# A change to a kernel

A Trainium2 kernel in Tile for eight cores. Each change is traced through the code before it is run; then its result is given, and at the end why.

## The inputs

From the reference program:

~~~python
kernel_name = 'mk_cond_resid_d2_seqx_r4_4d42ba'
~~~

The reference program's inputs, by name, type and shape, before any split over the cores:

~~~text
x: bfloat16 [32, 256, 256]
cond_1024: bfloat16 [32, 256]
L0_cond_base_up: bfloat16 [256, 256]
L0_cond_base_down: bfloat16 [256, 256]
L0_cond_ln_gamma: bfloat16 [256]
L0_cond_ln_beta: bfloat16 [256]
L0_cond_W1: bfloat16 [256, 256]
L0_cond_bias1: bfloat16 [256]
L0_cond_W2: bfloat16 [256, 8192]
L0_cond_bias2: bfloat16 [8192]
L1_cond_W: bfloat16 [256, 512]
L1_cond_b: bfloat16 [256]
L1_cond_alpha: bfloat16 [256]
~~~

## The kernel

This version passes the check below.

~~~python
import concourse.bass as bass
import concourse.tile as tile
from concourse import mybir
from concourse.masks import make_identity
from concourse.kernels.custom_comms.mesh import tile_mesh_allgather_device, tile_mesh_alltoall_device
from concourse.libnrt import PhysicalAddress, get_dma_mask_from_physical
from concourse.replica_groups import logical_to_physical_core_id
BF = mybir.dt.bfloat16
F32 = mybir.dt.float32
ACT = mybir.ActivationFunctionType
ALU = mybir.AluOpType
AX = mybir.AxisListType
CORES = ("core_a", "core_b", "hbm")
GROUP = [list(range(8))]
ALSO = {"j": "J", "l": "K", "P": "p", "E": "e", "M": "m", "R": "w", "c": "O", "C": "Q", "t": "r"}
ORDER = (
    "v-G1V-G0g1u-g0m1f1M0Z-s1B1Y-X-J1f0G2x1K1s0G3y1g2a1J0b1g3m2h1K0B0g1x0M3f2m1a0y0q1s2f1b0j2B2g0K2x2s1M0y2a2f3r1j1"
    "h0P1b2s3x1K1q0g2J3y1a1f0m2E1b1x3s0h2q2g1l3r0P0J0B3f2y3a3K0m1s2b3x0h1p2g3q1y0r2J2f1a0m3b0K2s1x2r1h3p1g0y2q3a2J1"
    "f3m0b2e0E2r3s3l1h0x1g2q0J3y1f0a1p3m2s0b1x3h2K3g1q2P0a3J0e1f2y3h1K0s2r0m1b3E3x0r2g3q1y0a0f1J2h3m3s1P2K2q3x2b0f3"
    "J1r1e0a2g0y2K1s3P1E2b2m0h0x1g2q0r3y1f0J3a1h2m2E1s0b1P3q2x3g1r0f2l3J0h1m1y3p0s2q1a3x0f1K0r2b3e3J2o1i1g3y0p2a0m3"
    "O1Q1b0e0h3g0x2S1h0K2q3m0a2f3y2q0f0E2b2s3o0i0R0P3g2j3t3h2O0Q0K3m2x3L1q2S0y3f2a3L2R2E3b3o2i2g3c2C2h3m3S2k2q3f3R1"
    "L0o3i3w3L3c3C3k3S3k1k0"
)
TOL_Z, TOL_MIN, TOL_MAX = 2.0 ** -10, 2.0 ** -6, 2.0 ** -4
SECANT = 0.85
def input_shard_spec():
    return {
        "x": (CORES, None, None),
        "L0_cond_W2": (None, CORES),
        "L0_cond_bias2": (CORES,),
    }
def kernel(tc, ins, outs):
    nc = tc.nc
    out = outs[0]
    pid = nc.sync.partition_id()
    from contextlib import ExitStack
    with ExitStack() as es:
        sb = es.enter_context(tc.sbuf_pool(name="sb", bufs=1))
        wk = es.enter_context(tc.sbuf_pool(name="wk", bufs=6))
        def tl(shape, dt, name):
            return sb.tile(shape, dt, name=name)
        def load(eng, name, shape, src, dt=BF):
            t = tl(shape, dt, name)
            eng.dma_start(out=t[:], in_=src)
            return t
        ident = tl([128, 128], BF, "ident")
        make_identity(nc, ident[:])
        mask = tl([32, 4], F32, "mask")
        warm = tl([1, 8], F32, "warm")
        nc.vector.memset(warm[:], 0.0)
        onerow = tl([1, 256], BF, "onerow")
        nc.vector.memset(onerow[:], 1.0)
        mhalf = tl([32, 1], F32, "mhalf")
        nc.vector.memset(mhalf[:], -0.5)
        hT = tl([128, 2, 32], BF, "hT")
        wsh = tl([128, 8, 32], BF, "wsh")
        wall = tl([128, 8, 32], BF, "wall")
        a1T = tl([32, 256], BF, "a1T")
        b2T = tl([32, 256], BF, "b2T")
        xT = tl([128, 2, 1024], BF, "xT")
        whT = tl([128, 2, 256], BF, "whT")
        wzT = tl([128, 2, 256], BF, "wzT")
        wuT = tl([128, 2, 256], BF, "wuT")
        leak = tl([128, 2], F32, "leak")
        nleak = tl([128, 2], F32, "nleak")
        leak0 = tl([128, 2], F32, "leak0")
        nleak0 = tl([128, 2], F32, "nleak0")
        dleak = tl([128, 2, 128], BF, "dleak")
        midT = tl([128, 2, 1024], BF, "midT")
        um = tl([32, 4, 256], BF, "um")
        vm = tl([32, 4, 256], BF, "vm")
        zT = tl([128, 4, 2, 256], BF, "zT")
        ident2 = tl([128, 128], BF, "ident2")
        nident = tl([128, 128], BF, "nident")
        H = [tl([128, 2, 258], BF, f"H{b}") for b in range(4)]
        psum = es.enter_context(tc.psum_pool(name="psum", bufs=4))
        def bank_a(shape, dt=F32):
            return psum.tile(shape, dt, name="A")
        def bank_b(shape, dt=F32):
            return psum.tile(shape, dt, name="B")
        def mm(*a, **k):
            nc.tensor.matmul(*a, skip_group_check=True, **k)
        def gate_z(p, b):
            for k in range(2):
                for o in range(2):
                    mm(p[:, o, :], wzT[:, k, o * 128:(o + 1) * 128], zT[:, b, k, :], start=o == 0 and k == 0, stop=o == 1 and k == 1)
        def gate_bias(p):
            for o in range(2):
                mm(p[:, o, :], brow[:, o * 128:(o + 1) * 128], onerow[:], start=False, stop=o == 1)
        EN = mybir.EngineType
        with tc.manual_schedule(engines={EN.PE, EN.SP, EN.Activation, EN.DVE, EN.Pool}):
            cond = load(nc.sync, "cond", [32, 256], ins["cond_1024"][:, :])
            vec = tl([128, 3, 2], BF, "vec")
            gam, bet, bi1 = (ins[k].rearrange("(p k) -> p k", k=2) for k in ("L0_cond_ln_gamma", "L0_cond_ln_beta", "L0_cond_bias1"))
            nc.sync.dma_start(out=vec[:, 0, :], in_=gam)
            nc.sync.dma_start(out=vec[:, 1, :], in_=bet)
            nc.sync.dma_start(out=vec[:, 2, :], in_=bi1)
            w1 = load(nc.sync, "w1", [128, 2, 256], ins["L0_cond_W1"].rearrange("(p k) i -> p k i", k=2))
            xt = tl([128, 8, 256], BF, "xt")
            xv = ins["x"].rearrange("b (h p) d -> p (b h) d", p=128)
            w2 = load(nc.sync, "w2", [128, 2, 1024], ins["L0_cond_W2"].rearrange("(p k) i -> p k i", k=2))
            nc.sync.dma_start(out=xt[:, 0:4, :], in_=xv[:, 0:4, :])
            bias2 = load(nc.sync, "bias2", [128, 8], ins["L0_cond_bias2"].rearrange("(p r) -> p r", r=8))
            wd = load(nc.sync, "wd", [128, 2, 256], ins["L0_cond_base_down"].rearrange("(k p) i -> p k i", p=128))
            wl = load(nc.sync, "wl", [128, 2, 512], ins["L1_cond_W"].rearrange("(k p) i -> p k i", p=128))
            h0 = load(nc.sync, "h0", [4, 256], ins["cond_1024"][bass.ds(pid * 4, 4), :])
            nc.sync.dma_start(out=xt[:, 4:8, :], in_=xv[:, 4:8, :])
            nc.scalar.activation(warm[:], warm[:], ACT.Gelu)
            zero = tl([128, 512], BF, "zero")
            nc.vector.memset(zero[:], 0.0)
            def keep_busy(n):
                t = bank_b([128, 512])
                for i in range(n):
                    nc.tensor.matmul(t[:], zero[:, 0:128], zero[:], start=True, stop=True)
            keep_busy(7)
            def tr(dst, srcs, eng):
                n = len(srcs) * 128
                t = bank_b([128, n], BF)
                for j, s in enumerate(srcs):
                    nc.tensor.transpose(t[:, j * 128:(j + 1) * 128], s, ident[:])
                eng(dst, t[:])
            vcopy, scopy = nc.vector.tensor_copy, nc.scalar.copy
            def x_pair(j):
                cs = slice(j * 512, (j + 1) * 512)
                for k in range(2):
                    tr(xT[:, k, cs], [xt[:, j * 4 + n, k * 128:(k + 1) * 128] for n in range(4)], (vcopy, scopy)[k])
            mid = {}
            def mid_base(j, l):
                mid[j, l] = bank_a([128, 512])
                for k in range(2):
                    mm(mid[j, l][:], wd[:, k, l * 128:(l + 1) * 128], xT[:, k, j * 512:(j + 1) * 512], start=k == 0, stop=False)
            def mid_end(j, l):
                mm(mid[j, l][:], b2T[:, l * 128:(l + 1) * 128], pair(um, j), start=False, stop=True)
                nc.scalar.activation(midT[:, l, j * 512:(j + 1) * 512], mid[j, l][:], ACT.Gelu)
            stat = wk.tile([32, 6], F32, name="stat")
            nc.vector.bn_stats(stat[:], cond[:])
            mv = wk.tile([32, 2], F32, name="mv")
            nc.vector.bn_aggr(mv[:], stat[:])
            vpe = wk.tile([32, 1], F32, name="vpe")
            nc.vector.tensor_scalar(vpe[:], mv[:, 1:2], 1e-5, None, op0=ALU.add)
            rstd = wk.tile([32, 1], F32, name="rstd")
            nc.gpsimd.tensor_tensor(rstd[:], vpe[:], mhalf[:], op=ALU.pow)
            nc.gpsimd.memset(mask[:], 1.0)
            nc.gpsimd.affine_select(out=mask[:], in_=mask[:], compare_op=ALU.is_ge, fill=0.0, base=0,
                                    pattern=[[-8, 4]], channel_multiplier=1)
            nc.gpsimd.affine_select(out=mask[:], in_=mask[:], compare_op=ALU.is_ge, fill=0.0, base=7,
                                    pattern=[[8, 4]], channel_multiplier=-1)
            for b in range(4):
                nc.gpsimd.memset(H[b][:], 0.0)
            cn = wk.tile([32, 256], BF, name="cn")
            nc.vector.tensor_scalar(cn[:], cond[:], mv[:, 0:1], rstd[:], op0=ALU.subtract, op1=ALU.mult)
            vecf = tl([128, 3, 2], F32, "vecf")
            nc.vector.tensor_copy(vecf[:, 0:2, :], vec[:, 0:2, :])
            cT = wk.tile([128, 2, 32], BF, name="cT")
            t = bank_b([128, 2, 32], BF)
            for k in range(2):
                nc.tensor.transpose(t[:, k, :], cn[:, k::2], ident[0:32, 0:32])
            keep_busy(1)
            for k in range(2):
                nc.vector.tensor_scalar(cT[:, k, :], t[:, k, :], vecf[:, 0, k:k + 1], vecf[:, 1, k:k + 1], op0=ALU.mult, op1=ALU.add)
            nc.vector.tensor_copy(vecf[:, 2, :], vec[:, 2, :])
            for i in range(2):
                t = bank_b([128, 32])
                for k in range(2):
                    nc.tensor.matmul(t[:], w1[:, k, i::2], cT[:, k, :], start=k == 0, stop=k == 1)
                nc.scalar.activation(hT[:, i, :], t[:], ACT.Gelu, bias=vecf[:, 2, i:i + 1])
            keep_busy(2)
            t = bank_b([128, 8, 32])
            w2v = w2[:].rearrange("p k (d r) -> p k d r", r=8)
            for r in range(8):
                for k in range(2):
                    nc.tensor.matmul(t[:, r, :], w2v[:, k, :, r], hT[:, k, :], start=k == 0, stop=k == 1)
            nc.vector.tensor_tensor(
                wsh[:].rearrange("p s (b r) -> p (s b) r", r=8), t[:].rearrange("p r b -> p b r"),
                bias2[:].unsqueeze(1).to_broadcast([128, 32, 8]), op=ALU.add)
            tile_mesh_alltoall_device(tc, wall[:], wsh[:], replica_groups=GROUP)
            nc.vector.tensor_scalar(ident2[:], ident[:], 2.0, None, op0=ALU.mult)
            nc.vector.tensor_scalar(nident[:], ident[:], -1.0, None, op0=ALU.mult)
            def rows(dst, s):
                t = bank_b([32, 256], BF)
                for k in range(2):
                    nc.tensor.transpose(t[:, k * 128:(k + 1) * 128], wall[:, 2 * s + k, :], ident[:])
                nc.vector.tensor_copy(dst[:], t[:])
            def low_rank_mm(s, src, j):
                ts = []
                for b in (2 * j, 2 * j + 1):
                    t = bank_b([32, 256])
                    for k in range(2):
                        nc.tensor.matmul(t[:], wall[:, 2 * s + k, :], src[:, k, b * 256:(b + 1) * 256], start=k == 0, stop=k == 1)
                    ts.append(t)
                return ts
            def low_rank_out(dst, ts, j, split):
                for q, t in enumerate(ts):
                    b = 2 * j + q
                    if split and q:
                        nc.scalar.activation(dst[:, b, :], t[:], ACT.Copy, scale=mask[:, b:b + 1])
                    else:
                        nc.vector.tensor_scalar(dst[:, b, :], t[:], mask[:, b:b + 1], None, op0=ALU.mult)
            def low_rank(dst, s, src, j, split):
                low_rank_out(dst, low_rank_mm(s, src, j), j, split)
            def pair(v, j):
                return v[:, 2 * j:2 * j + 2, :].rearrange("p b t -> p (b t)")
            def z_base(j, bank, split):
                cs = slice(j * 512, (j + 1) * 512)
                zp = []
                for l in range(2):
                    t = bank([128, 2, 256])
                    tf = t[:].rearrange("p b t -> p (b t)")
                    for k in range(2):
                        nc.tensor.matmul(tf, wuT[:, k, l * 128:(l + 1) * 128], midT[:, k, cs], start=k == 0, stop=False)
                    if l and split:
                        nc.tensor.matmul(tf, ident2[:], xT[:, l, cs], start=False, stop=False)
                    zp.append((t, tf))
                return zp
            def z_end(j, zp):
                for l in range(2):
                    nc.tensor.matmul(zp[l][1], a1T[:, l * 128:(l + 1) * 128], pair(vm, j), start=False, stop=True)
            def z_add(j, zp, l):
                nc.vector.scalar_tensor_tensor(zT[:, 2 * j:2 * j + 2, l, :], xT[:, l, j * 512:(j + 1) * 512].rearrange("p (b t) -> p b t", b=2),
                                               2.0, zp[l][0][:], op0=ALU.mult, op1=ALU.add)
            def z_copy(j, zp, l):
                nc.scalar.copy(zT[:, 2 * j:2 * j + 2, l, :], zp[l][0][:])
            x_pair(0)
            wu = load(nc.scalar, "wu", [128, 2, 256], ins["L0_cond_base_up"].rearrange("(k p) i -> p k i", p=128))
            alpha = load(nc.scalar, "alpha", [128, 2], ins["L1_cond_alpha"].rearrange("(k p) -> p k", p=128))
            brow = load(nc.scalar, "brow", [1, 256], ins["L1_cond_b"][:].unsqueeze(0))
            tr(wzT[:].rearrange("p k o -> p (k o)"), [wl[:, o, 256 + k * 128:256 + (k + 1) * 128] for k in range(2) for o in range(2)], vcopy)
            tr(whT[:].rearrange("p k o -> p (k o)"), [wl[:, o, k * 128:(k + 1) * 128] for k in range(2) for o in range(2)], scopy)
            mid_base(0, 0)
            mid_base(0, 1)
            x_pair(1)
            rows(b2T, 3)
            low_rank(um, 2, xT, 0, True)
            low_rank(um, 2, xT, 1, False)
            mid_end(0, 0)
            mid_end(0, 1)
            tr(wuT[:].rearrange("p k o -> p (k o)"), [wu[:, o, k * 128:(k + 1) * 128] for k in range(2) for o in range(2)], vcopy)
            mid_base(1, 0)
            mid_base(1, 1)
            mid_end(1, 0)
            mid_end(1, 1)
            rows(a1T, 0)
            low_rank(vm, 1, midT, 0, False)
            t = bank_b([128, 2, 4], BF)
            for k in range(2):
                nc.tensor.transpose(t[:, k, :], h0[:, k * 128:(k + 1) * 128], ident[0:4, 0:4])
            for b in range(4):
                nc.vector.tensor_copy(H[b][:, :, 1:2], t[:, :, b:b + 1])
            nc.gpsimd.tensor_scalar(leak[:], alpha[:], -1.0, 1.0, op0=ALU.mult, op1=ALU.add)
            nc.gpsimd.tensor_scalar(nleak[:], leak[:], -1.0, None, op0=ALU.mult)
            nc.gpsimd.tensor_scalar(leak0[:], leak[:], SECANT, None, op0=ALU.mult)
            nc.gpsimd.tensor_scalar(nleak0[:], leak[:], -SECANT, None, op0=ALU.mult)
            for k in range(2):
                nc.gpsimd.tensor_scalar(dleak[:, k, :], ident[:], leak[:, k:k + 1], None, op0=ALU.mult)
            z0 = z_base(0, bank_a, True)
            z_end(0, z0)
            z_add(0, z0, 0)
            nc.scalar.activation(warm[:], warm[:], ACT.Sigmoid)
            z_copy(0, z0, 1)
        obs = [tl([128, 512], BF, f"ob{b}") for b in range(4)]
        evs = [tl([128, 8, 512], BF, f"ev{b}") for b in range(4)]
        flag = tl([128, 4], BF, "flag")
        lim = tl([128, 4], F32, "lim")
        size = tl([128, 4], F32, "size")
        big = tl([128, 4], F32, "big")
        flags = tl([128, 8, 4], BF, "flags")
        ov = out.rearrange("(r b) (h p) d -> b p r h d", r=8, p=128)
        def flat(t):
            return t.rearrange("p k t -> p (k t)")
        if True:
            def gate_add(b, d):
                for k in range(2):
                    for o in range(2):
                        mm(P[b][:, o, 1:256], whT[:, k, o * 128:(o + 1) * 128], d[k], start=False, stop=o == 1 and k == 1)
            def evaluate(b, h, f=None):
                g = wk.tile([128, 2, 256], BF, name="g")
                nc.scalar.activation(g[:], P[b][:], ACT.Sigmoid)
                gz = wk.tile([128, 2, 256], BF, name="gz")
                nc.vector.tensor_tensor(gz[:], g[:], zT[:, b, :, :], op=ALU.mult)
                q = bank_b([128, 2, 256])
                for k in range(2):
                    mm(q[:, k, :], dleak[:, k, :], h[:, k, 1:257], start=k == 0, stop=False)
                mm(flat(q[:]), ident[:], flat(gz[:]), start=False, stop=True)
                if f is None:
                    f = wk.tile([128, 2, 256], BF, name="f")
                    f = f[:]
                nc.scalar.activation(f, q[:], ACT.Tanh)
                return f
            def residual(h, f):
                r = bank_b([128, 2, 256])
                mm(r[:], nident[:], h[:, :, 2:258], start=True, stop=False)
                mm(r[:], ident[:], f, start=False, stop=True)
                return r
            def newton(b, f, first=False):
                sq = wk.tile([128, 2, 256], BF, name="sq")
                nc.scalar.activation(sq[:], f, ACT.Square)
                J = wk.tile([128, 2, 256], BF, name="J")
                lk, nlk = (leak0, nleak0) if first else (leak, nleak)
                for k in range(2):
                    nc.gpsimd.tensor_scalar(J[:, k, :], sq[:, k, :], nlk[:, k:k + 1], lk[:, k:k + 1], op0=ALU.mult, op1=ALU.add)
                if first:
                    for k in range(2):
                        nc.vector.tensor_tensor_scan(H[b][:, k, 2:258], J[:, k, :], f[:, k, :], 0.0, op0=ALU.mult, op1=ALU.add)
                    return [H[b][:, k, 2:257] for k in range(2)]
                r = residual(H[b], f)
                d = wk.tile([128, 2, 256], BF, name="d")
                for k in range(2):
                    nc.vector.tensor_tensor_scan(d[:, k, :], J[:, k, :], r[:, k, :], 0.0, op0=ALU.mult, op1=ALU.add)
                nc.vector.tensor_tensor(H[b][:, :, 2:258], H[b][:, :, 2:258], d[:], op=ALU.add)
                return [d[:, k, 0:255] for k in range(2)]
            def rows_out(b, h, f):
                o_ps = bank_b([128, 256])
                for k in range(2):
                    mm(o_ps[:, k * 128:(k + 1) * 128], zT[:, b, k, h * 128:(h + 1) * 128], ident[:], start=k == 0, stop=False)
                for k in range(2):
                    mm(o_ps[:, k * 128:(k + 1) * 128], f(k, slice(h * 128, (h + 1) * 128)), ident[:], start=False, stop=k == 1)
                return o_ps
            def mean_abs(b):
                junk = wk.tile([128, 2, 256], BF, name="junk")
                nc.scalar.activation(junk[:], zT[:, b, :, :], ACT.Abs, accum_out=size[:, b:b + 1])
            def limits():
                nc.gpsimd.tensor_scalar(lim[:], size[:], TOL_Z / 512, TOL_MAX, op0=ALU.mult, op1=ALU.min)
                nc.gpsimd.tensor_scalar(lim[:], lim[:], TOL_MIN, None, op0=ALU.max)
            def peak_abs(b, r):
                nc.vector.tensor_reduce(big[:, b:b + 1], flat(r[:]), axis=AX.X, op=ALU.max, apply_absolute_value=True)
            def excess():
                nc.vector.tensor_tensor(flag[:], big[:], lim[:], op=ALU.subtract)
            def peak(b, h, f):
                r = wk.tile([128, 2, 256], BF, name="r")
                nc.vector.tensor_tensor(r[:], f, h[:, :, 2:258], op=ALU.subtract)
                peak_abs(b, r)
            def send(cc, b, n):
                for arm in tc.SwitchCoreId([mybir.EngineType.Pool, mybir.EngineType.SP], n=256):
                    me = arm.logical
                    rank = me % 8
                    node = arm.node_id_4
                    root = logical_to_physical_core_id(me - rank, node)
                    rpa = PhysicalAddress.from_phys(root, node_id=node)
                    if rank:
                        mask = get_dma_mask_from_physical(int(arm) % 128, root)
                        for h in range(2):
                            cs = slice(h * 256, (h + 1) * 256)
                            cc.remote_dma(evs[b][:, rank, cs], obs[b][:, cs], remote_sem=cc.sems[2 * b + h],
                                          pid=rpa.pnc, routing_id=rpa.rid, dma_engine_mask=mask)
                    else:
                        n_inc = sum(bin(get_dma_mask_from_physical(logical_to_physical_core_id(me + r, node), root)).count("1")
                                    for r in range(1, 8))
                        if n == 0:
                            cc.wait_entry_barrier(synchronizes=[e[:] for e in evs])
                        nc.sync.dma_start(out=ov[b, :, 0, :, :], in_=obs[b][:].rearrange("p (h d) -> p h d", h=2))
                        for h in range(2):
                            cs = slice(h * 256, (h + 1) * 256)
                            cc.wait_inc(cc.sems[2 * b + h], n_inc, acquire=[evs[b][:, :, cs]])
                            for r in (slice(1, 5), slice(5, 8)):
                                nc.sync.dma_start(out=ov[b, :, r, h, :], in_=evs[b][:, r, cs])
            first_it = dict(a=1, b=1, h=1, q=1, r=1, p=1, e=1, o=4, i=4, O=4, Q=4, S=4, w=4, k=4)
            count = {"S": 0}
            V = {}
            P = {}
            def new(name, b, it):
                t = V[name, b, it] = wk.tile([128, 2, 256], BF, name=name)
                return t
            def delta(b, it, k):
                if it == 0:
                    return H[b][:, k, 1:257]
                return V["d", b, it][:, k, 0:255]
            def step(kind, c):
                if c == "-":
                    if kind == "v":
                        V["v1"] = low_rank_mm(1, midT, 1)
                    elif kind == "u":
                        V["z1"] = z_base(1, bank_b, True)
                    elif kind == "V":
                        low_rank_out(vm, V["v1"], 1, False)
                    elif kind == "Z":
                        z_end(1, V["z1"])
                    elif kind == "Y":
                        z_add(1, V["z1"], 0)
                    else:
                        z_copy(1, V["z1"], 1)
                    return
                b = int(c)
                kind, moved = ALSO.get(kind, kind), kind in ALSO
                it = count[kind, b] = count.get((kind, b), first_it.get(kind, 0) - 1) + 1
                if kind == "B":
                    gate_bias(P[b])
                elif kind == "G":
                    P[b] = bank_a([128, 2, 256])
                    gate_z(P[b], b)
                elif kind in "ab":
                    k = "ab".index(kind)
                    for o in range(2):
                        mm(P[b][:, o, it > 1:256], whT[:, k, o * 128:(o + 1) * 128], delta(b, it - 1, k), start=False, stop=o == 1 and k == 1)
                elif kind == "g":
                    nc.scalar.activation(new("g", b, it)[:], P[b][:], ACT.Sigmoid)
                elif kind == "m":
                    (nc.gpsimd if moved else nc.vector).tensor_tensor(new("gz", b, it)[:], V["g", b, it][:], zT[:, b, :, :], op=ALU.mult)
                elif kind == "h":
                    q = V["q", b, it] = bank_b([128, 2, 256])
                    for k in range(2):
                        mm(q[:, k, :], dleak[:, k, :], H[b][:, k, 1:257], start=k == 0, stop=False)
                elif kind == "q":
                    mm(flat(V["q", b, it][:]), ident[:], flat(V["gz", b, it][:]), start=False, stop=True)
                elif kind == "f":
                    f = V["f", b, it] = new("f", b, it)[:]
                    nc.scalar.activation(f, V["q" if it else "gz", b, it][:], ACT.Tanh)
                elif kind == "s":
                    nc.scalar.activation(new("sq", b, it)[:], V["f", b, it], ACT.Square)
                elif kind in "JK":
                    J = new("J", b, it) if kind == "J" else V["J", b, it]
                    k = "JK".index(kind)
                    lk, nlk = (leak0, nleak0) if it == 0 else (leak, nleak)
                    (nc.vector if moved else nc.gpsimd).tensor_scalar(J[:, k, :], V["sq", b, it][:, k, :], nlk[:, k:k + 1], lk[:, k:k + 1], op0=ALU.mult, op1=ALU.add)
                elif kind == "r" and moved:
                    r = V["r0", b, it] = wk.tile([128, 256], BF, name="r0")
                    nc.vector.tensor_tensor(r[:], V["f", b, it][:, 0, :], H[b][:, 0, 2:258], op=ALU.subtract)
                elif kind == "r":
                    r = V["r0", b, it] = bank_b([128, 256])
                    mm(r[:], nident[:], H[b][:, 0, 2:258], start=True, stop=False)
                    mm(r[:], ident[:], V["f", b, it][:, 0, :], start=False, stop=True)
                elif kind == "p":
                    r = V["r1", b, it] = wk.tile([128, 256], BF, name="r1")
                    (nc.vector if moved else nc.gpsimd).tensor_tensor(r[:], V["f", b, it][:, 1, :], H[b][:, 1, 2:258], op=ALU.subtract)
                elif kind in "xy":
                    k = "xy".index(kind)
                    if it == 0:
                        nc.vector.tensor_tensor_scan(H[b][:, k, 2:258], V["J", b, it][:, k, :], V["f", b, it][:, k, :], 0.0, op0=ALU.mult, op1=ALU.add)
                    else:
                        if ("d", b, it) not in V:
                            new("d", b, it)
                        nc.vector.tensor_tensor_scan(V["d", b, it][:, k, :], V["J", b, it][:, k, :], V[f"r{k}", b, it][:], 0.0, op0=ALU.mult, op1=ALU.add)
                elif kind == "e":
                    (nc.gpsimd if moved else nc.vector).tensor_tensor(H[b][:, :, 2:258], H[b][:, :, 2:258], V["d", b, it][:], op=ALU.add)
                elif kind in "oi":
                    V[kind, b] = rows_out(b, "oi".index(kind), lambda k, sl: V["f", b, it][:, k, sl])
                elif kind in "OQ":
                    h = "OQ".index(kind)
                    (nc.vector.tensor_copy if moved else nc.scalar.copy)(obs[b][:, h * 256:(h + 1) * 256], V["oi"[h], b][:])
                elif kind == "S":
                    send(cc, b, count["S"])
                    count["S"] += 1
                elif kind == "w":
                    (nc.vector if moved else nc.gpsimd).tensor_tensor(new("w", b, it)[:], V["f", b, it], H[b][:, :, 2:258], op=ALU.subtract)
                elif kind == "k":
                    peak_abs(b, V["w", b, it])
                elif kind == "L":
                    mean_abs(b)
            with tc.collective(replica_groups=GROUP, shared_outs=[e[:] for e in evs] + [flags[:]], sems=9) as cc:
                with tc.manual_schedule(engines={EN.PE, EN.Activation, EN.DVE, EN.Pool}):
                    for i in range(0, len(ORDER), 2):
                        step(ORDER[i], ORDER[i + 1])
                    limits()
                    excess()
                cc.remote_dma_broadcast_einops(flags[:], flag[:], remote_sem=cc.sems[8], repeat="R p f -> S p R f")
                cc.wait_inc(cc.sems[8], 16, acquire=[flags[:]])
            def over(src, name):
                m = wk.tile([128, 1], BF, name=name + "m")
                nc.vector.tensor_reduce(m[:], src, axis=AX.X, op=ALU.max)
                t = bank_b([1, 128], BF)
                nc.tensor.transpose(t[:], m[:], ident[:])
                bad = wk.tile([1, 128], F32, name=name + "b")
                nc.vector.tensor_scalar(bad[:], t[:], 0.0, None, op0=ALU.is_le)
                v = wk.tile([1, 1], mybir.dt.int32, name=name)
                nc.vector.tensor_reduce(v[:], bad[:], axis=AX.X, op=ALU.min)
                return nc.values_load(v[:], min_val=0, max_val=1)
            with tc.If(over(flags[:].rearrange("p r f -> p (r f)"), "any") < 1):
                with tc.For_i(0, 8, 1):
                    for b in range(4):
                        gate_add(b, newton(b, evaluate(b, H[b])))
                for b in range(4):
                    peak(b, H[b], evaluate(b, H[b]))
                excess()
                with tc.If(over(flag[:], "own") < 1):
                    hs = tl([128, 2, 4], BF, "hs")
                    for b in range(4):
                        nc.vector.tensor_copy(hs[:, :, b:b + 1], H[b][:, :, 1:2])
                    with tc.For_i(0, 256, 1) as t:
                        p = bank_b([128, 2, 4])
                        for o in range(2):
                            os_ = slice(o * 128, (o + 1) * 128)
                            nc.tensor.matmul(p[:, o, :], brow[:, os_], onerow[:, 0:4], start=True, stop=False)
                            for k in range(2):
                                nc.tensor.matmul(p[:, o, :], whT[:, k, os_], hs[:, k, :], start=False, stop=False)
                            for k in range(2):
                                nc.tensor.matmul(p[:, o, :], wzT[:, k, os_], zT[:, :, k, bass.ds(t, 1)].rearrange("p b o -> p (b o)"), start=False, stop=k == 1)
                        g = wk.tile([128, 2, 4], F32, name="gs")
                        u = wk.tile([128, 2, 4], F32, name="us")
                        for o in range(2):
                            nc.scalar.activation(g[:, o, :], p[:, o, :], ACT.Sigmoid)
                            nc.vector.tensor_tensor(g[:, o, :], g[:, o, :], zT[:, :, o, bass.ds(t, 1)].rearrange("p b o -> p (b o)"), op=ALU.mult)
                            nc.vector.tensor_scalar(u[:, o, :], hs[:, o, :], leak[:, o:o + 1], None, op0=ALU.mult)
                        nc.vector.tensor_tensor(u[:], u[:], g[:], op=ALU.add)
                        nc.scalar.activation(hs[:], u[:], ACT.Tanh)
                        for b in range(4):
                            nc.vector.tensor_copy(H[b][:, :, bass.ds(t + 2, 1)], hs[:, :, b:b + 1])
                for b in range(4):
                    for h in range(2):
                        o_ps = rows_out(b, h, lambda k, sl: H[b][:, k, slice(sl.start + 2, sl.stop + 2)])
                        nc.scalar.copy(obs[b][:, h * 256:(h + 1) * 256], o_ps[:])
                    tile_mesh_allgather_device(tc, evs[b][:], obs[b][:], "R P F -> S P R F", replica_groups=GROUP)
                    for h in range(2):
                        nc.sync.dma_start(out=ov[b, :, :, h, :], in_=evs[b][:, :, h * 256:(h + 1) * 256])
~~~

## The check

Each version is built for the chip and then run in the instruction-level simulator with its race detector on. The run must end, and the outputs must be finite and agree with the reference within bounds. A version can fail by a data race, a semaphore race, a deadlock, NaN or inf, wrong values, a read of memory that it has not written, or a refusal by the build. The simulator fills memory that was never written with NaN and refuses most reads of bytes that still belong to an earlier tile. Tile gives a tile its slot at its first write; tiles of one tag take their slots in the order in which the code first writes them, while other ready work may be reordered; a deadlock over slots is found when the kernel is built.

## Change 1, to the kernel above

~~~diff
--- before.py
+++ after.py
@@ -14,12 +14,12 @@
 GROUP = [list(range(8))]
 ALSO = {"j": "J", "l": "K", "P": "p", "E": "e", "M": "m", "R": "w", "c": "O", "C": "Q", "t": "r"}
 ORDER = (
-    "v-G1V-G0g1u-g0m1f1M0Z-s1B1Y-X-J1f0G2x1K1s0G3y1g2a1J0b1g3m2h1K0B0g1x0M3f2m1a0y0q1s2f1b0j2B2g0K2x2s1M0y2a2f3r1j1"
-    "h0P1b2s3x1K1q0g2J3y1a1f0m2E1b1x3s0h2q2g1l3r0P0J0B3f2y3a3K0m1s2b3x0h1p2g3q1y0r2J2f1a0m3b0K2s1x2r1h3p1g0y2q3a2J1"
-    "f3m0b2e0E2r3s3l1h0x1g2q0J3y1f0a1p3m2s0b1x3h2K3g1q2P0a3J0e1f2y3h1K0s2r0m1b3E3x0r2g3q1y0a0f1J2h3m3s1P2K2q3x2b0f3"
-    "J1r1e0a2g0y2K1s3P1E2b2m0h0x1g2q0r3y1f0J3a1h2m2E1s0b1P3q2x3g1r0f2l3J0h1m1y3p0s2q1a3x0f1K0r2b3e3J2o1i1g3y0p2a0m3"
-    "O1Q1b0e0h3g0x2S1h0K2q3m0a2f3y2q0f0E2b2s3o0i0R0P3g2j3t3h2O0Q0K3m2x3L1q2S0y3f2a3L2R2E3b3o2i2g3c2C2h3m3S2k2q3f3R1"
-    "L0o3i3w3L3c3C3k3S3k1k0"
+    "v-G1V-G0g1u-W-D-g0m1f1M0Z-s1B1Y-X-J1f0G3x1K1s0G2y1g3a1j0b1g2K0m3B0g1x0M2f3m1a0y0B3s3f2b0j3h0K3g0x3h1q1s2y3a3f1"
+    "B2J2m0b3P1s1q0K2x2r1g3J1y2a2f0K1m3b2s0x1h3p0q3g2y1r0J0f3a1m2b1E1x0s3h2q2g1l0r3P3J3f2y0h1a0K3m1s2b0x3q1g0J2e0a3"
+    "f1y3r2K2s1x2E3b3h0j1g3r1m0P2K1q0x1h3p1f0y2a1a2s0p0y1b2m3g2E1b1e2q3g1j0r0m2f3K0m1h1x0s3p3q1r3y0f1h2J3q2a0P1s1K3"
+    "x3b0E0g0j1a3y3r1f2m0b3E3s2l1h0x1q0g3r2y1f0J2a1h3m3p2s0b1e1q3g1x2K2h1f3r0J0m1y2s3q1K0a2P0f1b2x0E2r3g2i1y0o1p3a0"
+    "j3O1m2b0Q1h2e0S1g0q2x3h0K3f2m0a3y3s2q0P2f0E3b3j2t2g3l2o0i0c0L0h3m3S0Q0x2q3y2f3a2L2R3E2b2o3R1g2i3c3L3R0S3h2m2Q3"
+    "k0L1q2f2k3o2R2i2c2k1Q2S2k2"
 )
 TOL_Z, TOL_MIN, TOL_MAX = 2.0 ** -10, 2.0 ** -6, 2.0 ** -4
 SECANT = 0.85
@@ -92,19 +92,20 @@
             cond = load(nc.sync, "cond", [32, 256], ins["cond_1024"][:, :])
             vec = tl([128, 3, 2], BF, "vec")
             gam, bet, bi1 = (ins[k].rearrange("(p k) -> p k", k=2) for k in ("L0_cond_ln_gamma", "L0_cond_ln_beta", "L0_cond_bias1"))
-            nc.sync.dma_start(out=vec[:, 0, :], in_=gam)
-            nc.sync.dma_start(out=vec[:, 1, :], in_=bet)
-            nc.sync.dma_start(out=vec[:, 2, :], in_=bi1)
+            nc.scalar.dma_start(out=vec[:, 0, :], in_=gam)
+            nc.scalar.dma_start(out=vec[:, 1, :], in_=bet)
+            nc.scalar.dma_start(out=vec[:, 2, :], in_=bi1)
+            bias2 = load(nc.scalar, "bias2", [128, 8], ins["L0_cond_bias2"].rearrange("(p r) -> p r", r=8))
             w1 = load(nc.sync, "w1", [128, 2, 256], ins["L0_cond_W1"].rearrange("(p k) i -> p k i", k=2))
             xt = tl([128, 8, 256], BF, "xt")
             xv = ins["x"].rearrange("b (h p) d -> p (b h) d", p=128)
             w2 = load(nc.sync, "w2", [128, 2, 1024], ins["L0_cond_W2"].rearrange("(p k) i -> p k i", k=2))
             nc.sync.dma_start(out=xt[:, 0:4, :], in_=xv[:, 0:4, :])
-            bias2 = load(nc.sync, "bias2", [128, 8], ins["L0_cond_bias2"].rearrange("(p r) -> p r", r=8))
             wd = load(nc.sync, "wd", [128, 2, 256], ins["L0_cond_base_down"].rearrange("(k p) i -> p k i", p=128))
+            nc.sync.dma_start(out=xt[:, 4:8, :], in_=xv[:, 4:8, :])
             wl = load(nc.sync, "wl", [128, 2, 512], ins["L1_cond_W"].rearrange("(k p) i -> p k i", p=128))
+            wu = load(nc.sync, "wu", [128, 2, 256], ins["L0_cond_base_up"].rearrange("(k p) i -> p k i", p=128))
             h0 = load(nc.sync, "h0", [4, 256], ins["cond_1024"][bass.ds(pid * 4, 4), :])
-            nc.sync.dma_start(out=xt[:, 4:8, :], in_=xv[:, 4:8, :])
             nc.scalar.activation(warm[:], warm[:], ACT.Gelu)
             zero = tl([128, 512], BF, "zero")
             nc.vector.memset(zero[:], 0.0)
@@ -136,10 +137,8 @@
             nc.vector.bn_stats(stat[:], cond[:])
             mv = wk.tile([32, 2], F32, name="mv")
             nc.vector.bn_aggr(mv[:], stat[:])
-            vpe = wk.tile([32, 1], F32, name="vpe")
-            nc.vector.tensor_scalar(vpe[:], mv[:, 1:2], 1e-5, None, op0=ALU.add)
             rstd = wk.tile([32, 1], F32, name="rstd")
-            nc.gpsimd.tensor_tensor(rstd[:], vpe[:], mhalf[:], op=ALU.pow)
+            nc.gpsimd.tensor_scalar(rstd[:], mv[:, 1:2], 1e-5, -0.5, op0=ALU.add, op1=ALU.pow)
             nc.gpsimd.memset(mask[:], 1.0)
             nc.gpsimd.affine_select(out=mask[:], in_=mask[:], compare_op=ALU.is_ge, fill=0.0, base=0,
                                     pattern=[[-8, 4]], channel_multiplier=1)
@@ -165,14 +164,16 @@
                     nc.tensor.matmul(t[:], w1[:, k, i::2], cT[:, k, :], start=k == 0, stop=k == 1)
                 nc.scalar.activation(hT[:, i, :], t[:], ACT.Gelu, bias=vecf[:, 2, i:i + 1])
             keep_busy(2)
-            t = bank_b([128, 8, 32])
             w2v = w2[:].rearrange("p k (d r) -> p k d r", r=8)
-            for r in range(8):
-                for k in range(2):
-                    nc.tensor.matmul(t[:, r, :], w2v[:, k, :, r], hT[:, k, :], start=k == 0, stop=k == 1)
-            nc.vector.tensor_tensor(
-                wsh[:].rearrange("p s (b r) -> p (s b) r", r=8), t[:].rearrange("p r b -> p b r"),
-                bias2[:].unsqueeze(1).to_broadcast([128, 32, 8]), op=ALU.add)
+            wshv = wsh[:].rearrange("p s (b r) -> p (s b) r", r=8)
+            for r0 in (0, 4):
+                t = bank_b([128, 4, 32])
+                for r in range(4):
+                    for k in range(2):
+                        nc.tensor.matmul(t[:, r, :], w2v[:, k, :, r0 + r], hT[:, k, :], start=k == 0, stop=k == 1)
+                nc.vector.tensor_tensor(
+                    wshv[:, :, r0:r0 + 4], t[:].rearrange("p r b -> p b r"),
+                    bias2[:, r0:r0 + 4].unsqueeze(1).to_broadcast([128, 32, 4]), op=ALU.add)
             tile_mesh_alltoall_device(tc, wall[:], wsh[:], replica_groups=GROUP)
             nc.vector.tensor_scalar(ident2[:], ident[:], 2.0, None, op0=ALU.mult)
             nc.vector.tensor_scalar(nident[:], ident[:], -1.0, None, op0=ALU.mult)
@@ -221,41 +222,40 @@
             def z_copy(j, zp, l):
                 nc.scalar.copy(zT[:, 2 * j:2 * j + 2, l, :], zp[l][0][:])
             x_pair(0)
-            wu = load(nc.scalar, "wu", [128, 2, 256], ins["L0_cond_base_up"].rearrange("(k p) i -> p k i", p=128))
             alpha = load(nc.scalar, "alpha", [128, 2], ins["L1_cond_alpha"].rearrange("(k p) -> p k", p=128))
             brow = load(nc.scalar, "brow", [1, 256], ins["L1_cond_b"][:].unsqueeze(0))
+            x_pair(1)
+            for j in range(2):
+                for l in range(2):
+                    mid_base(j, l)
             tr(wzT[:].rearrange("p k o -> p (k o)"), [wl[:, o, 256 + k * 128:256 + (k + 1) * 128] for k in range(2) for o in range(2)], vcopy)
-            tr(whT[:].rearrange("p k o -> p (k o)"), [wl[:, o, k * 128:(k + 1) * 128] for k in range(2) for o in range(2)], scopy)
-            mid_base(0, 0)
-            mid_base(0, 1)
-            x_pair(1)
+            low_rank(um, 2, xT, 0, True)
             rows(b2T, 3)
-            low_rank(um, 2, xT, 0, True)
             low_rank(um, 2, xT, 1, False)
             mid_end(0, 0)
             mid_end(0, 1)
+            rows(a1T, 0)
             tr(wuT[:].rearrange("p k o -> p (k o)"), [wu[:, o, k * 128:(k + 1) * 128] for k in range(2) for o in range(2)], vcopy)
-            mid_base(1, 0)
-            mid_base(1, 1)
             mid_end(1, 0)
             mid_end(1, 1)
-            rows(a1T, 0)
             low_rank(vm, 1, midT, 0, False)
             t = bank_b([128, 2, 4], BF)
             for k in range(2):
                 nc.tensor.transpose(t[:, k, :], h0[:, k * 128:(k + 1) * 128], ident[0:4, 0:4])
+            h0T = wk.tile([128, 2, 4], BF, name="h0T")
+            nc.vector.tensor_copy(h0T[:], t[:])
             for b in range(4):
-                nc.vector.tensor_copy(H[b][:, :, 1:2], t[:, :, b:b + 1])
+                nc.gpsimd.tensor_copy(H[b][:, :, 1:2], h0T[:, :, b:b + 1])
             nc.gpsimd.tensor_scalar(leak[:], alpha[:], -1.0, 1.0, op0=ALU.mult, op1=ALU.add)
             nc.gpsimd.tensor_scalar(nleak[:], leak[:], -1.0, None, op0=ALU.mult)
             nc.gpsimd.tensor_scalar(leak0[:], leak[:], SECANT, None, op0=ALU.mult)
             nc.gpsimd.tensor_scalar(nleak0[:], leak[:], -SECANT, None, op0=ALU.mult)
             for k in range(2):
                 nc.gpsimd.tensor_scalar(dleak[:, k, :], ident[:], leak[:, k:k + 1], None, op0=ALU.mult)
+            nc.scalar.activation(warm[:], warm[:], ACT.Sigmoid)
             z0 = z_base(0, bank_a, True)
             z_end(0, z0)
             z_add(0, z0, 0)
-            nc.scalar.activation(warm[:], warm[:], ACT.Sigmoid)
             z_copy(0, z0, 1)
         obs = [tl([128, 512], BF, f"ob{b}") for b in range(4)]
         evs = [tl([128, 8, 512], BF, f"ev{b}") for b in range(4)]
@@ -366,7 +366,13 @@
                 return V["d", b, it][:, k, 0:255]
             def step(kind, c):
                 if c == "-":
-                    if kind == "v":
+                    if kind == "W":
+                        t = V["wh"] = bank_b([128, 4, 128], BF)
+                        for j in range(4):
+                            nc.tensor.transpose(t[:, j, :], wl[:, j % 2, (j // 2) * 128:(j // 2 + 1) * 128], ident[:])
+                    elif kind in "HD":
+                        (scopy if kind == "H" else vcopy)(whT[:].rearrange("p k o -> p (k o)"), V["wh"][:].rearrange("p j o -> p (j o)"))
+                    elif kind == "v":
                         V["v1"] = low_rank_mm(1, midT, 1)
                     elif kind == "u":
                         V["z1"] = z_base(1, bank_b, True)
~~~

### Trace

1. Hunks in the diff's order.
   - `ORDER`: new interleaving, with new `W-` and `D-`. It touches tags A and B, the wk tags, `obs` and the sends.
   - Loads: vec and `bias2` go to the scalar queue; `wu` goes to sync, and the second half of `xt` moves on sync.
   - `vpe` is dropped; `rstd` is one Pool `tensor_scalar`.
   - `wsh` is built in two halves from two B tiles [128, 4, 32].
   - Prologue: all four `mid_base` calls run early, the whT transpose is removed, `h0T` is new, and the Sigmoid warm-up moves.
   - `step`: `W` transposes wl into a B bank, `D`/`H` copy it to whT.

2. Loads. `vec[:, 0:2, :]` is read by the `vecf` copy and `bias2` by the wsh add, both after their DMAs in the code. `wu` is loaded under the same name before its transposes. Each read follows a traced write.

3. `rstd`: `mv[:, 1:2]` is SBUF [32, 1], so Pool touches no PSUM. It computes (var + 1e-5)^-0.5, as before. `mhalf` becomes unused, which is harmless.

4. wsh halves. For r0 = 0 the tile takes r = 0..3 and the add writes `wshv[:, :, 0:4]` from [128, 32, 4]. For r0 = 4 it uses `w2v[..., 4 + r]` and writes 4:8. All 8 columns are covered before the alltoall. Each tile is 512 B per partition, inside one bank.

5. Tag A. Could four early mid tiles starve z0? Allocations are mid00, mid01, mid10, mid11, z0a, z0b, P1, P0, P3, P2. z0a and z0b need mid00 and mid01, whose Gelu reads in `mid_end(0, *)` come earlier. P1 and P0 take the mid10 and mid11 slots, also read. P3 and P2 take the z0 slots after `z_add` and `z_copy`. Four slots suffice.

6. whT. The old write is gone; `D-` is at position 8 of `ORDER`. Its first reader is `a1`, well after. `wl[:, j % 2, (j // 2) * 128 ...]` gives (o, k) = (0,0), (1,0), (0,1), (1,1), matching the old list over k then o. Of the transposed weights, only `wzT` is needed by G1 and G0. This order holds.

7. `h0T`: DVE copies PSUM to SBUF, then Pool reads SBUF. Pool's H memsets precede these copies in the code, and the write to column 1 follows the zeroing. Legal on both engines.

8. Tag B in `ORDER`: can an allocation meet a tile whose release is behind it on PE? v1a, v1b, z1a, z1b come first; then set each allocation against the tile four allocations before it: wh against v1a (read at `V-`), h0 against v1b, h1 against z1a (`Y-` earlier), r1 against z1b (`X-`), h3 against wh (`D-`), r0 against h0 (f0 earlier). In the middle: r2 against r0 (x0 earlier), h0 against h2 (f2), r1 against r3 (x3), h3 against h1 (f1). In line 4: h1 against r1 (x1), r0 against h0 (f0), r3 against r2 (x2), i1 against h3 (f3), o1 against h1 (f1). At the end: h2 against r0, h0 against r3 (x3 just before), o0 against i1 (Q1), i0 against o1 (O1), h3 against h2 (f2), o3 against h0 (f0), i3 against o0 (c0), h2 against i0 (Q0), o2 against h3 (f3), i2 against o3 (c3). No cycle over the B slots.

9. Iteration counts. f for batch 1: lines 1, 1, 3, 3, 4, so it = 0..4. Batch 2: lines 1, 2, 4, 5, 6. Batch 0: one per line, 1 to 5. Batch 3 likewise. So `V["f", b, 4]` exists when o, i and w ask for it. `x` precedes `e` each time, and J/K precede x/y (j0 .. K0 .. x0 .. y0). `a1` ahead of `y1` in line 3 reads only `d[:, 0]`, written by x1.

10. Outputs. What fills `obs[b]` before `S` reads it? `c` is `ALSO` for O (half 0, columns 0:256) and `Q` writes columns 256:512. Batch 1: `O1 m2 b0 Q1 h2 e0 S1`, both halves first. Batch 2: `c2 k1 Q2 S2`, both first. Batch 0: `o0 i0 c0 L0 h3 m3 S0 Q0`. Here S0 comes before Q0.

11. Batch 0 followed through. `send(cc, 0, n)` runs for h = 0 and 1, reading `obs[b][:, cs]` with cs = 0:256 and 256:512 in `remote_dma`, and the root does `nc.sync.dma_start(out=ov[b, :, 0, :, :], in_=obs[b][:]...)`. When S0 is traced, the only write to `obs[0]` is c0, columns 0:256. Does an earlier write cover 256:512? `obs` is made by `tl(...)` with distinct names and no memset. The fallback's writes are later. Dependencies come from access history, so the read cannot wait for a later write; Q0 is instead placed behind the read. Columns 256:512 are therefore unwritten when both DMAs read them.

12. Batch 3 has the same shape: `c3 L3 R0 S3 h2 m2 Q3`. The old string had `O0 Q0 ... S0` and `c3 C3 k3 S3`, with both halves ahead of each send. The S handler is untouched, so nothing delays the send.

13. Ranking. Banks, tags and operands show no build fault. The certain fault is the send of batch 0's upper half before its first write, repeated for batch 3. It holds on every schedule, since the code order itself is wrong. The unwritten bytes are NaN-filled, but the root event is a read of never-written memory. The forecast is a failure on that read, with NaN in the output as the nearest alternative label.

Verdict before the run: it reads memory that it has not written, or goes out of bounds (chance of passing: 4 in 100).

### Result

The version was refused by the build.

~~~text
AssertionError: tensor_scalar on nc.gpsimd: op0=add and op1=pow must each be one of bypass, add, subtract, mult, max, min, is_equal, is_gt, is_ge, is_le, is_lt, the Pool engine's TENSOR_SCALAR op set (neuron-cc: NCC_IXCG966 "Instruction engine check failed (Pool)"; a bit-vector op pair is a Vector-engine-only form there, NCC_IBIR766). not_equal and the bit-vector ops run on nc.vector.tensor_scalar; divide, pow, mod and abs_max on neither engine's tensor_scalar
~~~

## Trying a fix

The build refuses the Pool `tensor_scalar` that writes `rstd`, because op1=pow is outside the op set that the message lists; op0=add is inside it. The change set this off by folding the DVE add into `vpe` and the Pool `tensor_tensor` pow with `mhalf` into one instruction. The message also excludes pow from the vector engine's `tensor_scalar`, so changing engine does not help. The repair needs an accepted pow form: the add into `vpe` and the `tensor_tensor` pow, both of which the passing kernel used. `mhalf` is still filled. Steps 10 to 12 found a second fault, in `ORDER`: S0 precedes Q0 and S3 precedes Q3, so the sends read columns 256:512 of `obs[0]` and `obs[3]` unwritten. Each send has to follow its `Q`; moving only the sends keeps the new compute order.

~~~diff
--- before.py
+++ after.py
@@ -19,5 +19,5 @@
     "f1y3r2K2s1x2E3b3h0j1g3r1m0P2K1q0x1h3p1f0y2a1a2s0p0y1b2m3g2E1b1e2q3g1j0r0m2f3K0m1h1x0s3p3q1r3y0f1h2J3q2a0P1s1K3"
     "x3b0E0g0j1a3y3r1f2m0b3E3s2l1h0x1q0g3r2y1f0J2a1h3m3p2s0b1e1q3g1x2K2h1f3r0J0m1y2s3q1K0a2P0f1b2x0E2r3g2i1y0o1p3a0"
-    "j3O1m2b0Q1h2e0S1g0q2x3h0K3f2m0a3y3s2q0P2f0E3b3j2t2g3l2o0i0c0L0h3m3S0Q0x2q3y2f3a2L2R3E2b2o3R1g2i3c3L3R0S3h2m2Q3"
+    "j3O1m2b0Q1h2e0S1g0q2x3h0K3f2m0a3y3s2q0P2f0E3b3j2t2g3l2o0i0c0L0h3m3Q0S0x2q3y2f3a2L2R3E2b2o3R1g2i3c3L3R0h2m2Q3S3"
     "k0L1q2f2k3o2R2i2c2k1Q2S2k2"
 )
@@ -139,5 +139,7 @@
             nc.vector.bn_aggr(mv[:], stat[:])
             rstd = wk.tile([32, 1], F32, name="rstd")
-            nc.gpsimd.tensor_scalar(rstd[:], mv[:, 1:2], 1e-5, -0.5, op0=ALU.add, op1=ALU.pow)
+            vpe = wk.tile([32, 1], F32, name="vpe")
+            nc.vector.tensor_scalar(vpe[:], mv[:, 1:2], 1e-5, None, op0=ALU.add)
+            nc.gpsimd.tensor_tensor(rstd[:], vpe[:], mhalf[:], op=ALU.pow)
             nc.gpsimd.memset(mask[:], 1.0)
             nc.gpsimd.affine_select(out=mask[:], in_=mask[:], compare_op=ALU.is_ge, fill=0.0, base=0,
~~~

The restored pair built in the passing kernel, and `vpe` adds only one small tile. With the sends moved, every `obs` half is written before it is read, and the order of the sends stays 1, 0, 3, 2. The PE, DVE and bank B orders are unchanged, and each B slot's last reader still precedes its reuse. The remaining risk is a further fault in the new order or prologue that the build refusal hid. Chance of passing: 85 in 100.

The patched version passed the check.

The run confirms that the patched version builds and passes in the simulator; it was not run on a chip. For the check, the `rstd` hunk cures the refusal and gives up the fused instruction. The `ORDER` hunk puts both halves before each send and gives up the earlier places of S0 and S3. No run tested either hunk alone, so the need for the second rests on the code. The forecast's "The PE, DVE and bank B orders are unchanged" holds for the `ORDER` hunk only: the `rstd` hunk puts one more instruction, the add into `vpe`, on DVE.

## Why change 1 failed

The rule is the checker's, stated in its message: both operations of a Pool `tensor_scalar` must come from the set that it lists. Before the change, the power was taken by a Pool `tensor_tensor` with its exponent in a tensor, a form that passes the check. For the second fault, each half of `obs` must be written in the code before the send that reads it, because a read cannot wait for a later write.

On a chip. The build refuses this version, so no program exists and nothing reaches a chip.

The trace in hindsight. Step 3 missed the fault. It checked that `mv[:, 1:2]` is SBUF [32, 1] and that the formula is unchanged, then closed, without asking whether `op1=ALU.pow` is legal in a Pool `tensor_scalar`. The diff showed the opcode changing from `tensor_tensor` to `tensor_scalar`, and every other Pool `tensor_scalar` printed uses only `mult`, `add`, `min` or `max`. The new form had no passing precedent here, which was a reason for doubt; the refusal itself needed knowledge of the checker's rule.

Step 13's "Banks, tags and operands show no build fault" inherits the gap. A refusal by the build also comes before any read, so the run could not end in the read of unwritten memory that step 13 and the verdict forecast.

The second fault, in steps 10 to 12, follows from the printed order. No run showed it, because the build stopped first, and the patched version mended both faults at once.

To carry over. When two instructions are fused into one Pool `tensor_scalar`, check each of `op0` and `op1` against the ops that this instruction accepts; `pow` accepted in a Pool `tensor_tensor` does not make it legal there.
